# PSUM bank split of the attention phases (score, maxima and scratch banks) and the queue that carries the row-maximum DMA

A Trainium2 kernel in raw Bass, reviewed for correctness before it was run.

## The reference

~~~python
import numpy as np
import jax
import jax.numpy as jnp
def _softmax(x, axis=-1):
    return jax.nn.softmax(x, axis=axis)
def _gelu(x):
    return jax.nn.gelu(x, approximate=True)
def _silu(x):
    return jax.nn.silu(x)
def _sigmoid(x):
    return jax.nn.sigmoid(x)
def _layernorm(x, axis=-1, eps=1e-05):
    m = jnp.mean(x, axis=axis, keepdims=True)
    v = jnp.var(x, axis=axis, keepdims=True)
    return (x - m) / jnp.sqrt(v + eps)
def _scatter_add(tgt, idx, src, axis=0):
    return tgt.at[idx].add(src)
def _segment_sum(src, seg, n):
    return jax.ops.segment_sum(src, seg, n)
kernel_name = 'mk_seq_postln_d2_jaxref_r8_23d393'
def setup_inputs(seed: int=0):
    np.random.seed(seed)
    _w = jnp.asarray
    def _L0_attn_setup():
        import jax, jax.numpy as jnp
        import numpy as np
        import math
        N_HEAD = 16
        N_EMBD = 128
        HEAD_DIM = N_EMBD // N_HEAD
        ROPE_BASE = 10000.0
        def _rope_cos_sin(T, dh, dtype):
            inv_freq = 1.0 / ROPE_BASE ** (jnp.arange(0, dh, 2, dtype=jnp.float32) / dh)
            freqs = jnp.arange(T, dtype=jnp.float32)[:, None] * inv_freq[None, :]
            cos = jnp.repeat(jnp.cos(freqs), 2, axis=-1).astype(dtype)
            sin = jnp.repeat(jnp.sin(freqs), 2, axis=-1).astype(dtype)
            return (cos, sin)
        def _apply_rope(x, cos, sin):
            x_even = x[..., ::2]
            x_odd = x[..., 1::2]
            x_rot = jnp.stack((-x_odd, x_even), axis=-1).reshape(x.shape)
            return x * cos + x_rot * sin
        key = jax.random.key(seed)
        k1, k2, k3 = jax.random.split(key, 3)
        B, T, C = (2, 256, N_EMBD)
        x = jax.random.normal(k1, (B, T, C), dtype=jnp.float32)
        Wqkv = jax.random.normal(k2, (C, 3 * C), dtype=jnp.float32) * (1.0 / math.sqrt(C))
        Wproj = jax.random.normal(k3, (C, C), dtype=jnp.float32) * (1.0 / math.sqrt(C))
        return {'x': x, 'Wqkv': Wqkv, 'Wproj': Wproj}
    _L0_attn_in = _L0_attn_setup()
    def _L0_ffn_setup():
        import jax, jax.numpy as jnp
        import numpy as np
        import math
        D_MODEL = 128
        D_FF = 512
        NUM_EXPERTS = 8
        NUM_SHARED = 1
        E_ROUTED = NUM_EXPERTS - NUM_SHARED
        TOP_K = 2
        CAP_FACTOR = 1.25
        B, S = (4, 256)
        T = B * S
        CAPACITY = math.ceil(CAP_FACTOR * T * TOP_K / E_ROUTED)
        SHARED_SCALE = 1.0
        def _layernorm(x, g, b, eps=1e-05):
            mu = jnp.mean(x, axis=-1, keepdims=True)
            var = jnp.mean((x - mu) ** 2, axis=-1, keepdims=True)
            return (x - mu) * jax.lax.rsqrt(var + eps) * g + b
        key = jax.random.key(seed)
        ks = jax.random.split(key, 10)
        s = 0.02
        return {'x': jax.random.normal(ks[0], (B, S, D_MODEL), dtype=jnp.float32), 'ln_g': jnp.ones((D_MODEL,), jnp.float32), 'ln_b': jnp.zeros((D_MODEL,), jnp.float32), 'Wr': jax.random.normal(ks[1], (D_MODEL, E_ROUTED), jnp.float32) * s, 'W1': jax.random.normal(ks[2], (E_ROUTED, D_MODEL, D_FF), jnp.float32) * s, 'W3': jax.random.normal(ks[3], (E_ROUTED, D_MODEL, D_FF), jnp.float32) * s, 'W2': jax.random.normal(ks[4], (E_ROUTED, D_FF, D_MODEL), jnp.float32) * s, 'W1s': jax.random.normal(ks[5], (D_MODEL, D_FF), jnp.float32) * s, 'W3s': jax.random.normal(ks[6], (D_MODEL, D_FF), jnp.float32) * s, 'W2s': jax.random.normal(ks[7], (D_FF, D_MODEL), jnp.float32) * s}
    _L0_ffn_in = _L0_ffn_setup()
    def _L1_attn_setup():
        import jax, jax.numpy as jnp
        import numpy as np
        NUM_HEADS = 16
        def _rope_tables(seq_len, head_dim, dtype):
            pos = jnp.arange(seq_len, dtype=jnp.float32)
            inv = jnp.power(10000.0, -2.0 * jnp.arange(head_dim // 2, dtype=jnp.float32) / head_dim)
            ang = pos[:, None] * inv[None, :]
            cos = jnp.repeat(jnp.cos(ang), 2, axis=-1).astype(dtype)
            sin = jnp.repeat(jnp.sin(ang), 2, axis=-1).astype(dtype)
            return (cos[None, None], sin[None, None])
        def _rotate_half_interleaved(x):
            x2 = jnp.stack([-x[..., 1::2], x[..., ::2]], axis=-1)
            return x2.reshape(x.shape)
        key = jax.random.key(seed)
        k0, k1, k2, k3 = jax.random.split(key, 4)
        B, N, C = (2, 256, 128)
        s = 1.0 / np.sqrt(C)
        return {'x': jax.random.normal(k0, (B, N, C), dtype=jnp.float32), 'Wq': jax.random.normal(k1, (C, C), dtype=jnp.float32) * s, 'Wk': jax.random.normal(k2, (C, C), dtype=jnp.float32) * s, 'Wv': jax.random.normal(k3, (C, C), dtype=jnp.float32) * s}
    _L1_attn_in = _L1_attn_setup()
    def _L1_ffn_setup():
        import jax, jax.numpy as jnp
        import numpy as np
        D_IN, D_HID = (128, 512)
        def _ternary(key, shape):
            return jax.random.randint(key, shape, -1, 2).astype(jnp.float32)
        def _tlin(x, w, s):
            return jnp.einsum('bsi,oi->bso', x, w) * s
        key = jax.random.key(seed)
        ks = jax.random.split(key, 12)
        inv = lambda fan: 1.0 / np.sqrt(fan).astype(np.float32)
        return {'x': jax.random.normal(ks[0], (4, 256, D_IN), dtype=jnp.float32), 'w1_w': _ternary(ks[1], (D_HID, D_IN)), 'w1_s': jax.random.uniform(ks[2], (D_HID,), dtype=jnp.float32) * inv(D_IN), 'w2_w': _ternary(ks[3], (D_HID, D_IN)), 'w2_s': jax.random.uniform(ks[4], (D_HID,), dtype=jnp.float32) * inv(D_IN), 'h1_w': _ternary(ks[5], (D_HID, D_HID)), 'h1_s': jax.random.uniform(ks[6], (D_HID,), dtype=jnp.float32) * inv(D_HID), 'h2_w': _ternary(ks[7], (D_HID, D_HID)), 'h2_s': jax.random.uniform(ks[8], (D_HID,), dtype=jnp.float32) * inv(D_HID), 'w3_w': _ternary(ks[9], (D_IN, D_HID)), 'w3_s': jax.random.uniform(ks[10], (D_IN,), dtype=jnp.float32) * inv(D_HID)}
    _L1_ffn_in = _L1_ffn_setup()
    _d = {'L0_attn_x': _L0_attn_in['x'], 'L0_attn_Wqkv': _L0_attn_in['Wqkv'], 'L0_attn_Wproj': _L0_attn_in['Wproj'], 'L0_ffn_ln_g': _L0_ffn_in['ln_g'], 'L0_ffn_ln_b': _L0_ffn_in['ln_b'], 'L0_ffn_Wr': _L0_ffn_in['Wr'], 'L0_ffn_W1': _L0_ffn_in['W1'], 'L0_ffn_W3': _L0_ffn_in['W3'], 'L0_ffn_W2': _L0_ffn_in['W2'], 'L0_ffn_W1s': _L0_ffn_in['W1s'], 'L0_ffn_W3s': _L0_ffn_in['W3s'], 'L0_ffn_W2s': _L0_ffn_in['W2s'], 'L1_attn_Wq': _L1_attn_in['Wq'], 'L1_attn_Wk': _L1_attn_in['Wk'], 'L1_attn_Wv': _L1_attn_in['Wv'], 'L1_ffn_w1_w': _L1_ffn_in['w1_w'], 'L1_ffn_w1_s': _L1_ffn_in['w1_s'], 'L1_ffn_w2_w': _L1_ffn_in['w2_w'], 'L1_ffn_w2_s': _L1_ffn_in['w2_s'], 'L1_ffn_h1_w': _L1_ffn_in['h1_w'], 'L1_ffn_h1_s': _L1_ffn_in['h1_s'], 'L1_ffn_h2_w': _L1_ffn_in['h2_w'], 'L1_ffn_h2_s': _L1_ffn_in['h2_s'], 'L1_ffn_w3_w': _L1_ffn_in['w3_w'], 'L1_ffn_w3_s': _L1_ffn_in['w3_s']}
    _x0 = _d['L0_attn_x']
    _d['L0_attn_x'] = jax.random.normal(jax.random.fold_in(jax.random.key(seed), 1), (8, 512, 128), dtype=_x0.dtype)
    del _x0
    return _d
def reference(L0_attn_x, L0_attn_Wqkv, L0_attn_Wproj, L0_ffn_ln_g, L0_ffn_ln_b, L0_ffn_Wr, L0_ffn_W1, L0_ffn_W3, L0_ffn_W2, L0_ffn_W1s, L0_ffn_W3s, L0_ffn_W2s, L1_attn_Wq, L1_attn_Wk, L1_attn_Wv, L1_ffn_w1_w, L1_ffn_w1_s, L1_ffn_w2_w, L1_ffn_w2_s, L1_ffn_h1_w, L1_ffn_h1_s, L1_ffn_h2_w, L1_ffn_h2_s, L1_ffn_w3_w, L1_ffn_w3_s):
    def _L0_attn_ref(x, Wqkv, Wproj):
        import jax, jax.numpy as jnp
        import numpy as np
        import math
        N_HEAD = 16
        N_EMBD = 128
        HEAD_DIM = N_EMBD // N_HEAD
        ROPE_BASE = 10000.0
        def _rope_cos_sin(T, dh, dtype):
            inv_freq = 1.0 / ROPE_BASE ** (jnp.arange(0, dh, 2, dtype=jnp.float32) / dh)
            freqs = jnp.arange(T, dtype=jnp.float32)[:, None] * inv_freq[None, :]
            cos = jnp.repeat(jnp.cos(freqs), 2, axis=-1).astype(dtype)
            sin = jnp.repeat(jnp.sin(freqs), 2, axis=-1).astype(dtype)
            return (cos, sin)
        def _apply_rope(x, cos, sin):
            x_even = x[..., ::2]
            x_odd = x[..., 1::2]
            x_rot = jnp.stack((-x_odd, x_even), axis=-1).reshape(x.shape)
            return x * cos + x_rot * sin
        B, T, C = x.shape
        H, Dh = (N_HEAD, HEAD_DIM)
        qkv = x @ Wqkv
        q, k, v = jnp.split(qkv, 3, axis=-1)
        Q = q.reshape(B, T, H, Dh).transpose(0, 2, 1, 3)
        K = k.reshape(B, T, H, Dh).transpose(0, 2, 1, 3)
        V = v.reshape(B, T, H, Dh).transpose(0, 2, 1, 3)
        cos, sin = _rope_cos_sin(T, Dh, x.dtype)
        Q = _apply_rope(Q, cos, sin)
        K = _apply_rope(K, cos, sin)
        scores = jnp.einsum('bhqd,bhkd->bhqk', Q, K) / math.sqrt(Dh)
        causal = jnp.tril(jnp.ones((T, T), dtype=bool))
        scores = jnp.where(causal, scores, jnp.finfo(scores.dtype).min)
        attn = jax.nn.softmax(scores, axis=-1)
        y = jnp.einsum('bhqk,bhkd->bhqd', attn, V)
        y = y.transpose(0, 2, 1, 3).reshape(B, T, C)
        return y @ Wproj
    def _L0_ffn_ref(x, ln_g, ln_b, Wr, W1, W3, W2, W1s, W3s, W2s):
        import jax, jax.numpy as jnp
        import numpy as np
        import math
        D_MODEL = 128
        D_FF = 512
        NUM_EXPERTS = 8
        NUM_SHARED = 1
        E_ROUTED = NUM_EXPERTS - NUM_SHARED
        TOP_K = 2
        CAP_FACTOR = 1.25
        B, S = (4, 256)
        T = B * S
        CAPACITY = math.ceil(CAP_FACTOR * T * TOP_K / E_ROUTED)
        SHARED_SCALE = 1.0
        def _layernorm(x, g, b, eps=1e-05):
            mu = jnp.mean(x, axis=-1, keepdims=True)
            var = jnp.mean((x - mu) ** 2, axis=-1, keepdims=True)
            return (x - mu) * jax.lax.rsqrt(var + eps) * g + b
        Bx, Sx, D = x.shape
        Tn = Bx * Sx
        h = _layernorm(x, ln_g, ln_b).reshape(Tn, D)
        logits = h @ Wr
        top_vals, top_idx = jax.lax.top_k(logits, TOP_K)
        gates = jax.nn.softmax(top_vals, axis=-1)
        idx = top_idx.T.reshape(-1)
        gat = gates.T.reshape(-1)
        tok = jnp.tile(jnp.arange(Tn), TOP_K)
        onehot = jax.nn.one_hot(idx, E_ROUTED, dtype=jnp.int32)
        pos = jnp.sum(jnp.cumsum(onehot, axis=0) * onehot, axis=-1) - 1
        keep = pos < CAPACITY
        pos_c = jnp.where(keep, pos, CAPACITY)
        xe = jnp.zeros((E_ROUTED, CAPACITY, D), h.dtype).at[idx, pos_c].set(h[tok], mode='drop')
        a = jnp.einsum('ecd,edf->ecf', xe, W1)
        b = jnp.einsum('ecd,edf->ecf', xe, W3)
        ye = jnp.einsum('ecf,efd->ecd', jax.nn.silu(a) * b, W2)
        out_slots = ye[jnp.clip(idx, 0, E_ROUTED - 1), jnp.clip(pos_c, 0, CAPACITY - 1)]
        out_slots = out_slots * (gat * keep.astype(gat.dtype))[:, None]
        routed = jnp.zeros((Tn, D), h.dtype).at[tok].add(out_slots)
        shared = jax.nn.silu(h @ W1s) * (h @ W3s) @ W2s
        out = routed + SHARED_SCALE * shared
        return out.reshape(Bx, Sx, D)
    def _L1_attn_ref(x, Wq, Wk, Wv):
        import jax, jax.numpy as jnp
        import numpy as np
        NUM_HEADS = 16
        def _rope_tables(seq_len, head_dim, dtype):
            pos = jnp.arange(seq_len, dtype=jnp.float32)
            inv = jnp.power(10000.0, -2.0 * jnp.arange(head_dim // 2, dtype=jnp.float32) / head_dim)
            ang = pos[:, None] * inv[None, :]
            cos = jnp.repeat(jnp.cos(ang), 2, axis=-1).astype(dtype)
            sin = jnp.repeat(jnp.sin(ang), 2, axis=-1).astype(dtype)
            return (cos[None, None], sin[None, None])
        def _rotate_half_interleaved(x):
            x2 = jnp.stack([-x[..., 1::2], x[..., ::2]], axis=-1)
            return x2.reshape(x.shape)
        B, N, C = x.shape
        H = NUM_HEADS
        D = C // H
        scale = D ** (-0.5)
        def heads(y):
            return y.reshape(B, N, H, D).transpose(0, 2, 1, 3)
        q = heads(x @ Wq.T)
        k = heads(x @ Wk.T)
        v = heads(x @ Wv.T)
        cos, sin = _rope_tables(N, D, x.dtype)
        q = q * cos + _rotate_half_interleaved(q) * sin
        k = k * cos + _rotate_half_interleaved(k) * sin
        attn = jnp.einsum('bhnd,bhmd->bhnm', q, k) * scale
        attn = jax.nn.softmax(attn, axis=-1)
        out = jnp.einsum('bhnm,bhmd->bhnd', attn, v)
        return out.transpose(0, 2, 1, 3).reshape(B, N, C)
    def _L1_ffn_ref(x, w1_w, w1_s, w2_w, w2_s, h1_w, h1_s, h2_w, h2_s, w3_w, w3_s):
        import jax, jax.numpy as jnp
        import numpy as np
        D_IN, D_HID = (128, 512)
        def _ternary(key, shape):
            return jax.random.randint(key, shape, -1, 2).astype(jnp.float32)
        def _tlin(x, w, s):
            return jnp.einsum('bsi,oi->bso', x, w) * s
        h = jax.nn.silu(_tlin(x, w1_w, w1_s)) * _tlin(x, w2_w, w2_s)
        h = jax.nn.gelu(_tlin(h, h1_w, h1_s), approximate=False)
        h = jax.nn.gelu(_tlin(h, h2_w, h2_s), approximate=False)
        return _tlin(h, w3_w, w3_s)
    x = L0_attn_x
    x = _layernorm(x + _L0_attn_ref(x, L0_attn_Wqkv, L0_attn_Wproj), axis=-1)
    x = _layernorm(x + _L0_ffn_ref(x, L0_ffn_ln_g, L0_ffn_ln_b, L0_ffn_Wr, L0_ffn_W1, L0_ffn_W3, L0_ffn_W2, L0_ffn_W1s, L0_ffn_W3s, L0_ffn_W2s), axis=-1)
    x = _layernorm(x + _L1_attn_ref(x, L1_attn_Wq, L1_attn_Wk, L1_attn_Wv), axis=-1)
    x = _layernorm(x + _L1_ffn_ref(x, L1_ffn_w1_w, L1_ffn_w1_s, L1_ffn_w2_w, L1_ffn_w2_s, L1_ffn_h1_w, L1_ffn_h1_s, L1_ffn_h2_w, L1_ffn_h2_s, L1_ffn_w3_w, L1_ffn_w3_s), axis=-1)
    return x
_drawn_inputs = setup_inputs
def setup_inputs(seed=0):
    import zlib
    import numpy as np
    out = dict(_drawn_inputs(seed))
    spreads = {'L0_ffn_ln_g': (1.0, 0.6), 'L0_ffn_ln_b': (0.0, 0.8)}
    factors = {'L0_ffn_Wr': 8.0,
     'L0_ffn_W1': 8.0,
     'L0_ffn_W3': 8.0,
     'L0_ffn_W2': 8.0,
     'L0_ffn_W1s': 4.341,
     'L0_ffn_W3s': 4.288,
     'L0_ffn_W2s': 4.293,
     'L1_ffn_w1_w': 8.0,
     'L1_ffn_w1_s': 8.0,
     'L1_ffn_w2_w': 8.0,
     'L1_ffn_w2_s': 8.0,
     'L1_ffn_h1_w': 8.0,
     'L1_ffn_h1_s': 8.0,
     'L1_ffn_h2_w': 8.0,
     'L1_ffn_h2_s': 8.0,
     'L1_ffn_w3_w': 8.0,
     'L1_ffn_w3_s': 8.0}
    for name, (base, spread) in spreads.items():
        noise = np.random.default_rng([zlib.crc32(name.encode()), seed]).standard_normal(out[name].shape)
        drawn = base * np.exp(spread * noise) if base else spread * noise
        out[name] = jnp.asarray(drawn.astype(out[name].dtype))
    for name, factor in factors.items():
        out[name] = (out[name] * factor).astype(out[name].dtype)
    return out
~~~

## The kernel before

This version passed the check below.

Parts that the change does not touch are left out, as marked.

~~~python
import concourse.bass as bass
from concourse import mybir
from contextlib import ExitStack
F32 = mybir.dt.float32
BF16 = mybir.dt.bfloat16
F32R = mybir.dt.float32r
ALU = mybir.AluOpType
ACT = mybir.ActivationFunctionType
AX = mybir.AxisListType
P = 128
C = 128
B, T = 8, 512
QT = T // P
NT = B * QT
H, D = 16, 8
HG = 4
NG = H // HG
PARTS = 3
QUAD = 32
KROWS = 3 * D
SWAP = [(i + QUAD // 2) % QUAD for i in range(QUAD)]
VW = 32
EPS = 1e-5
NEWTON = 3
def by_itself(eng, sem):
    eng.sem_inc(sem, 1)
def layernorm_phase(dve, out, src, stats, mv, rs, tmp, sem, n, phase, past=None):
# ... lines 28 to 47 left out
    elif phase < 5 + 3 * NEWTON:
        k, part = divmod(phase - 5, 3)
        if part == 0:
            dve.tensor_tensor(t, y, y, ALU.mult).then_inc(sem, 1)
# ... lines 52 to 60 left out
LN_PHASES = 6 + 3 * NEWTON
LN_DONE = [QT, 2 * QT, 2 * QT + 1, 2 * QT + 3, 2 * QT + 4] + [2 * QT + 5 + k for k in range(3 * NEWTON)] + \
          [3 * QT + 4 + 3 * NEWTON]
LN_STEPS = LN_DONE[-1]
def layernorm(dve, out, src, stats, mv, rs, tmp, sem, n, past):
    for phase in range(LN_PHASES):
        layernorm_phase(dve, out, src, stats, mv, rs, tmp, sem, n, phase, past)
def layernorm_scales(dve, src, stats, mv, rs, shift, tmp, sem, n, past, tiles):
    var, y, half, t = (tmp[:, i, :] for i in range(4))
    I32 = mybir.dt.int32
    base = n * scale_steps(tiles)
    def wait(done):
        dve.wait_ge(sem, base + done)
    by_itself(dve, past)
    for i in range(tiles):
        dve.bn_stats(stats[:, i, :], src[:, i, :]).then_inc(sem, 1)
    wait(tiles)
    by_itself(dve, past)
    for i in range(tiles):
        dve.bn_aggr(mv[:, i, :], stats[:, i, :]).then_inc(sem, 1)
    wait(2 * tiles)
    dve.tensor_scalar(var, mv[:, :, 1], EPS, None, ALU.add).then_inc(sem, 1)
    dve.tensor_scalar(half, mv[:, :, 1], EPS, -0.5, ALU.add, ALU.mult).then_inc(sem, 1)
    wait(2 * tiles + 1)
    dve.tensor_scalar(t.bitcast(I32), var.bitcast(I32), 1, None, ALU.arith_shift_right).then_inc(sem, 1)
    wait(2 * tiles + 3)
    dve.tensor_scalar(y.bitcast(I32), t.bitcast(I32), -1.0, float(0x5F3759DF), ALU.mult, ALU.add).then_inc(sem, 1)
    for k in range(NEWTON):
        wait(2 * tiles + 4 + 3 * k)
        dve.tensor_tensor(t, y, y, ALU.mult).then_inc(sem, 1)
        wait(2 * tiles + 5 + 3 * k)
        dve.tensor_tensor(t, t, half, ALU.mult).then_inc(sem, 1)
        wait(2 * tiles + 6 + 3 * k)
        dve.scalar_tensor_tensor(rs if k == NEWTON - 1 else y, t, 1.5, y, ALU.add, ALU.mult).then_inc(sem, 1)
    wait(2 * tiles + 4 + 3 * NEWTON)
    dve.scalar_tensor_tensor(shift, mv[:, :, 0], -1.0, rs, ALU.mult, ALU.mult).then_inc(sem, 1)
def scale_steps(tiles):
    return 2 * tiles + 5 + 3 * NEWTON
def after(eng, sem, count):
    if count > 0:
        eng.wait_ge(sem, count)
class Shapes:
    def __init__(self, causal):
        if causal:
            self.score = [[(0, 0, T)], [(1, 0, T - P), (3, T - P, P)], [(2, 0, T - 2 * P)]]
            self.maxima = [[(3, 0, T)], [(2, 0, T - P), (0, T - P, P)], [(1, 0, T - 2 * P)]]
            self.values = {9: [(0, 0, 0)], 11: [(0, 0, 1)], 1: [(1, 1, 0), (1, 1, 1)], 3: [(1, 3, 0), (1, 3, 1)],
                           5: [(1, 2, 0), (1, 2, 1)]}
            self.order = [0, 1, 3, 2]
            self.out_at = 6
            self.small = {3: "maxT", 9: "norm"}
            self.large = {(0, 11): ("yT", -1), (1, 5): ("proj", -1), (1, 11): ("v", 1), (2, 5): ("xT", 2),
                          (2, 11): ("k", 2), (3, 7): ("q", 2)}
        else:
            self.score = [[(j, 0, T)] for j in range(QT)]
            self.maxima = [[(i, 0, T)] for i in range(QT)]
            self.values = {7: [(0, 0, 0)], 9: [(0, 0, 1)], 11: [(0, 1, 0)], 13: [(0, 1, 1)], 15: [(0, 2, 0)],
                           1: [(1, 2, 1)], 3: [(1, 3, 0)], 5: [(1, 3, 1)]}
            self.order = [0, 1, 2, 3]
            self.out_at = 5
            self.small = {1: "maxT", 11: "norm"}
            self.large = {(0, 15): ("v", 1), (2, 7): ("xT", 2), (2, 15): ("k", 2), (3, 7): ("q", 2)}
        self.tiles = len(self.score)
        self.units = self.tiles * HG
        self.tile_of = {j: k for k, pieces in enumerate(self.score) for j, _, _ in pieces}
        self.piece_of = {j: (col, w) for pieces in self.score for j, col, w in pieces}
    def values_done(self, n, j):
        return n * QT + self.order.index(j) + 1
    def tile_free(self, n, k):
        return max(self.values_done(n, j) for j, _, _ in self.score[k])
    def jobs(self, n, step):
        b, t = divmod(n, NG)
        out = []
        if step in self.small:
            name = self.small[step]
            if name == "maxT" and n + 1 < B * NG:
                out.append((name, n + 1))
            if name == "norm" and n > 0:
                out.append((name, n - 1))
        if (t, step) in self.large:
            name, ahead = self.large[t, step]
            if 0 <= b + ahead < B:
                out.append((name, b + ahead))
        return out
    def behind(self, n, u, lag):
        at = n * self.units + u - lag
        return self.jobs(*divmod(at, self.units)) if at >= 0 else []
    def ring(self, start, end, banks):
        order = start + [job for n in range(B * NG) for step in range(self.units) for job in self.jobs(n, step)] + end
        assert len(set(order)) == len(order)
        return {job: (i % banks, order[i - banks] if i >= banks else None) for i, job in enumerate(order)}
class AttentionSemaphores:
    def __init__(self, nc, ctx):
        def sem(name):
            return ctx.enter_context(nc.semaphore("a_" + name))
        small = ("xT", "k", "q", "v", "maxT", "norm", "yT", "proj")
        self.ones, self.vinit = sem("ones"), sem("vinit")
        self.load = [sem(f"load{b}") for b in range(B)]
        self.score, self.exp = sem("score"), sem("exp")
        self.max, self.mx = sem("max"), sem("mx")
        self.mask = sem("mask")
        self.pv, self.oT = sem("pv"), sem("oT")
        self.made = {n: sem("made_" + n) for n in small}
        self.read = {n: sem("read_" + n) for n in small}
        self.swap = {n: sem("swap_" + n) for n in "kq"}
        self.turn = {n: sem("turn_" + n) for n in "kq"}
        self.hi = {n: sem("hi_" + n) for n in "kq"}
        self.lo = {n: sem("lo_" + n) for n in "kq"}
        self.kst = [sem(f"kst{r}") for r in range(2)]
        self.qst = [sem(f"qst{r}") for r in range(2)]
        self.mst = sem("mst")
        self.den = sem("den")
        self.res = sem("res")
        self.ln = sem("ln")
    def clear(self, sp):
        sp.sem_clear(range(self.ones.num, self.ln.num + 1))
def attention(nc, sems, x, x_dram, ident, maskw, weights, wproj, cos, sin, tag, ahead=None):
    causal = maskw is not None
    sh = Shapes(causal)
    U = sh.units
    G = B * NG
    SB, MB, XB = 3, 3, 1
    START = [("xT", 0), ("k", 0), ("q", 0), ("v", 0), ("xT", 1), ("k", 1), ("q", 1), ("maxT", 0)]
    END = [("norm", G - 1)] + ([("yT", B - 1), ("proj", B - 1)] if causal else [])
    place = sh.ring(START, END, XB)
    with ExitStack() as ctx:
        def psum(name, shape, dt=F32):
            return ctx.enter_context(nc.psum_tensor(tag + name, shape, dt))
        def sbuf(name, shape, dt=F32):
            return ctx.enter_context(nc.sbuf_tensor(tag + name, shape, dt))
        qst = [sbuf(f"qst{r}", [P, NG, T], F32R) for r in range(2)]
        kst = [sbuf(f"kst{r}", [P, NG, T], F32R) for r in range(2)]
        vst = [sbuf(f"vst{r}", [P, QT, H, VW]) for r in range(2)]
        prob = [sbuf(f"prob{k}", [P, HG, T]) for k in range(sh.tiles)]
        xT = sbuf("xT", [C, T])
        raw = {n: sbuf("raw_" + n, [C, T]) for n in "kq"}
        rot = {n: sbuf("rot_" + n, [C, T]) for n in "kq"}
        full = {n: sbuf("full_" + n, [C, T]) for n in "kq"}
        hi = {n: sbuf("hi_" + n, [C, T], F32R) for n in "kq"}
        lo = {n: sbuf("lo_" + n, [C, T], F32R) for n in "kq"}
        mx = [sbuf(f"mx{i}", [P, P]) for i in range(2)]
        mrow = [sbuf(f"mrow{i}", [HG * QT, P], F32R) for i in range(2)]
        junk = [sbuf(f"junk{i}", [P, T]) for i in range(MB)] if causal else None
        oT = sbuf("oT", [P, T])
        rden = sbuf("rden", [P, QT, HG])
        y = sbuf("y", [P, QT, C])
        yT = sbuf("yT", [C, T]) if causal else None
        stats = sbuf("stats", [P, QT, 6])
        mv = sbuf("mv", [P, QT, 2])
        lntmp = sbuf("lntmp", [P, 4, QT])
        rs = sbuf("rs", [P, QT])
        ps_s = [psum(f"ps_s{i}", [P, T]) for i in range(SB)]
        ps_m = [psum(f"ps_m{i}", [P, T]) for i in range(MB)]
        ps_o = psum("ps_o", [P, T])
        ps_j = [psum(f"ps_x{i}", [P, T]) for i in range(XB)]
        s_ones, s_vinit, s_load = sems.ones, sems.vinit, sems.load
        s_score, s_exp, s_max, s_mx, s_mask, s_pv, s_oT = (sems.score, sems.exp, sems.max, sems.mx, sems.mask, sems.pv,
                                                           sems.oT)
        s_made, s_read, s_swap, s_turn, s_hi, s_lo = sems.made, sems.read, sems.swap, sems.turn, sems.hi, sems.lo
        s_kst, s_qst, s_mst, s_den, s_res, s_ln = sems.kst, sems.qst, sems.mst, sems.den, sems.res, sems.ln
        STACK = 3 * HG * 16
        def stacked(b):
            return (b // 2 + 1) * STACK
        with nc.Block() as block:
            @block.sync
            def _(sp):
                def stack(b):
                    r = b % 2
                    if b >= 2:
                        sp.wait_ge(s_score, (b - 1) * NG * U)
                    for name, dst, s_dst, hi_rows, lo_rows in (("k", kst[r], s_kst[r], (D, 2 * D), (0,)),
                                                               ("q", qst[r], s_qst[r], (0, D), (2 * D,))):
                        sp.wait_ge(s_hi[name], b + 1)
                        for i in range(HG):
                            for row in hi_rows:
                                sp.dma_start(dst[QUAD * i + row:QUAD * i + row + D, :, :].bitcast(F32),
                                             hi[name][QUAD * i:QUAD * i + QUAD, :].bitcast(F32)).then_inc(s_dst, 16)
                        sp.wait_ge(s_lo[name], b + 1)
                        for i in range(HG):
                            for row in lo_rows:
                                sp.dma_start(dst[QUAD * i + row:QUAD * i + row + D, :, :].bitcast(F32),
                                             lo[name][QUAD * i:QUAD * i + QUAD, :].bitcast(F32)).then_inc(s_dst, 16)
                def max_row(n):
                    b, t = divmod(n, NG)
                    sp.wait_ge(s_read["maxT"], n + 1)
                    sp.dma_start(qst[b % 2][KROWS:P:QUAD, t, :].bitcast(F32).rearrange("i (j q) -> i j q", j=QT),
                                 mrow[n % 2][:, :].bitcast(F32)).then_inc(s_mst, 16)
                if causal:
                    for b in range(B):
                        sp.dma_start(x[:, QT * b:QT * b + QT, :], x_dram[b]).then_inc(s_load[b], 16)
                sp.wait_ge(s_ones, 2)
                stack(0)
                max_row(0)
                if ahead is not None:
                    ahead(sp)
                for n in range(G):
                    if n + 1 < G:
                        max_row(n + 1)
                    if n % NG == 0 and n // NG + 1 < B:
                        stack(n // NG + 1)
            def rope(eng, b, name, step):
                if step == 0:
                    eng.wait_ge(s_swap[name], b + 1)
                    eng.tensor_tensor(rot[name][:, :], rot[name][:, :], sin[:, :], ALU.mult).then_inc(s_turn[name], 1)
                elif step == 1:
                    eng.wait_ge(s_read[name], b + 1)
                    eng.tensor_tensor(full[name][:, :], raw[name][:, :], cos[:, :], ALU.mult).then_inc(s_turn[name], 1)
                elif step == 2:
                    if b > 0:
                        eng.wait_ge((s_kst if name == "k" else s_qst)[(b - 1) % 2], stacked(b - 1))
                    eng.wait_ge(s_turn[name], 3 * b + 2)
                    eng.tensor_tensor(hi[name][:, :], full[name][:, :], rot[name][:, :], ALU.add).then_inc(s_hi[name], 1)
                elif step == 3:
                    eng.wait_ge(s_hi[name], b + 1)
                    eng.tensor_tensor(full[name][:, :], full[name][:, :], rot[name][:, :], ALU.add).then_inc(s_turn[name], 1)
                else:
                    eng.wait_ge(s_turn[name], 3 * b + 3)
                    eng.tensor_tensor(lo[name][:, :], full[name][:, :], hi[name][:, :].bitcast(F32), ALU.subtract)\
                        .then_inc(s_lo[name], 1)
            @block.gpsimd
            def _(pool):
                for r in range(2):
                    pool.memset(kst[r][:, :, :].bitcast(F32), 1.0).then_inc(s_ones, 1)
                for step in range(5):
                    rope(pool, 0, "k", step)
                for name in "kq":
                    for step in range(5):
                        rope(pool, 1, name, step)
                def hide(n, j):
                    k, (col, _) = sh.tile_of[j], sh.piece_of[j]
                    pool.wait_ge(s_exp, n * U + (k + 1) * HG)
                    diag = prob[k][:, :, col:col + P]
                    pool.affine_select(out=diag, in_=diag, compare_op=ALU.is_ge, fill=0.0, base=0,
                                       pattern=[[0, HG], [1, P]], channel_multiplier=-1).then_inc(s_mask, 1)
                for n in range(G):
                    b, t = divmod(n, NG)
                    name, batch = ("k", b + 2) if t == 3 else ("q", b + 1)
                    busy = (t == 3 and b + 2 < B) or (t == 0 and 2 <= b + 1 < B)
                    if causal:
                        hide(n, 0)
                    for step in (0, 1):
                        if busy:
                            rope(pool, batch, name, step)
                    if causal:
                        hide(n, 1)
                        hide(n, 3)
                    for step in (2, 3, 4):
                        if busy:
                            rope(pool, batch, name, step)
                    if causal:
                        hide(n, 2)
            @block.scalar
            def _(act):
                def read_out(name, n):
                    act.wait_ge(s_made[name], n + 1)
                    ps_x = ps_j[place[name, n][0]]
                    if name == "xT":
                        if n:
                            act.wait_ge(s_made["v"], n)
                        ins = act.activation(xT[:, :], ps_x[:, :], ACT.Copy)
                    elif name in "kq":
                        if n:
                            act.wait_ge(s_swap[name], n)
                            act.wait_ge(s_turn[name], 3 * n)
                        ins = act.activation(raw[name][:, :], ps_x[:, :], ACT.Copy)
                    elif name == "v":
                        if n < 2:
                            act.wait_ge(s_vinit, 4)
                        else:
                            act.wait_ge(s_pv, (n - 1) * NG * QT)
                        ins = act.activation(vst[n % 2][:, :, :, 0:D],
                                             ps_x[:, :].rearrange("p (j h d) -> p j h d", j=QT, h=H), ACT.Copy)
                    elif name == "maxT":
                        if n >= 2:
                            act.wait_ge(s_mst, (n - 1) * 16)
                        ins = act.activation(mrow[n % 2][:, :], ps_x[0:HG * QT, 0:P], ACT.Copy, scale=-1.0)
                    else:
                        assert name == "yT"
                        if n:
                            act.wait_ge(s_made["proj"], n)
                        ins = act.activation(yT[:, :], ps_x[:, :], ACT.Copy)
                    ins.then_inc(s_read[name], 1)
                def exponentials(n, u):
                    k, i = divmod(u, HG)
                    g = n * U + u
                    w = sum(w for _, _, w in sh.score[k])
                    act.wait_ge(s_score, g + 1)
                    if i == 0 and n:
                        act.wait_ge(s_pv, sh.tile_free(n - 1, k))
                    act.activation(prob[k][:, i, 0:w], ps_s[g % SB][:, 0:w], ACT.Exp, scale=float(D) ** -0.5)\
                        .then_inc(s_exp, 1)
                def out_read(n):
                    act.wait_ge(s_pv, (n + 1) * QT)
                    if n:
                        act.wait_ge(s_made["norm"], n)
                    act.activation(oT[:, :], ps_o[:, :], ACT.Copy).then_inc(s_oT, 1)
                for name, n in START:
                    read_out(name, n)
                for n in range(G):
                    for u in range(U):
                        exponentials(n, u)
                        if u == sh.out_at and n:
                            out_read(n - 1)
                        for name, m in sh.behind(n, u, 1):
                            if name not in ("norm", "proj"):
                                read_out(name, m)
                out_read(G - 1)
                if causal:
                    read_out("yT", B - 1)
            @block.tensor
            def _(pe):
                def warm(n, u):
                    g = n * U + u + 1
                    r, t = min(n + 1, G - 1) // NG % 2, min(n + 1, G - 1) % NG
                    after(pe, s_exp, g - SB + 1)
                    for i in range(HG):
                        pe.matmul(ps_s[g % SB][VW * i:VW * i + VW, 0:2 * P], kst[r][:, t, VW * i:VW * i + VW].bitcast(F32),
                                  kst[r][:, t, 0:2 * P].bitcast(F32), start=True, stop=True)
                def job(name, n):
                    slot, before = place[name, n]
                    ps_x = ps_j[slot]
                    if before is not None:
                        pe.wait_ge(s_read[before[0]], before[1] + 1)
                    if name == "xT":
                        if causal:
                            pe.wait_ge(s_load[n], 16)
                        for i in range(QT):
                            last = pe.transpose(ps_x[:, P * i:P * i + P], x[:, QT * n + i, :], ident[:, :])
                    elif name in "kq":
                        pe.wait_ge(s_read["xT"], n + 1)
                        last = pe.matmul(ps_x[:, :], weights[name][:, :], xT[:, :], start=True, stop=True)
                    elif name == "v":
                        for i in range(QT):
                            last = pe.matmul(ps_x[:, P * i:P * i + P], xT[:, P * i:P * i + P], weights["v"][:, :],
                                             start=True, stop=True)
                    elif name == "maxT":
                        pe.wait_ge(s_mx, (n + 1) * U)
                        last = pe.transpose(ps_x[:, 0:P], mx[n % 2][:, :], ident[:, :])
                    elif name == "norm":
                        pe.wait_ge(s_oT, n + 1)
                        for i in range(QT):
                            last = pe.transpose(ps_x[:, P * i:P * i + P], oT[:, P * i:P * i + P], ident[:, :])
                    elif name == "yT":
                        pe.wait_ge(s_read["norm"], (n + 1) * NG)
                        for i in range(QT):
                            last = pe.transpose(ps_x[:, P * i:P * i + P], y[:, i, :], ident[:, :])
                    else:
                        assert name == "proj"
                        pe.wait_ge(s_read["yT"], n + 1)
                        for i in range(QT):
                            last = pe.matmul(ps_x[:, P * i:P * i + P], yT[:, P * i:P * i + P], wproj[:, :],
                                             start=True, stop=True)
                    last.then_inc(s_made[name], 1)
                def scores(n, u):
                    b, t = divmod(n, NG)
                    r, (k, i), g = b % 2, divmod(u, HG), n * U + u
                    if u == 0:
                        pe.wait_ge(s_mst, (n + 1) * 16)
                    after(pe, s_exp, g - SB + 1)
                    lo_row, end = QUAD * i, QUAD * i + KROWS + 1
                    for j, col, w in sh.score[k]:
                        last = pe.matmul(ps_s[g % SB][:, col:col + w], kst[r][lo_row:end, t, P * j:P * j + P],
                                         qst[r][lo_row:end, t, T - w:T], start=True, stop=True)
                    last.then_inc(s_score, 1)
                def maxima(n, u):
                    b, t = divmod(n, NG)
                    r, (k, i), g = b % 2, divmod(u, HG), n * U + u
                    if u == 0 and t == 0:
                        pe.wait_ge(s_kst[r], stacked(b))
                        pe.wait_ge(s_qst[r], stacked(b))
                    i = (i + 2) % HG
                    after(pe, s_mx, g - MB + 1)
                    lo_row, end = QUAD * i, QUAD * i + KROWS
                    for j, col, w in sh.maxima[k]:
                        last = pe.matmul(ps_m[g % MB][:, col:col + w], qst[r][lo_row:end, t, P * j:P * j + P],
                                         kst[r][lo_row:end, t, 0:w], start=True, stop=True)
                    last.then_inc(s_max, 1)
                def values(n, j, half):
                    b, t = divmod(n, NG)
                    k, (col, w) = sh.tile_of[j], sh.piece_of[j]
                    if causal:
                        pe.wait_ge(s_mask, sh.values_done(n, j))
                    else:
                        pe.wait_ge(s_exp, n * U + (k + 1) * HG)
                    if j == 0 and half == 0:
                        after(pe, s_oT, n)
                        if t == 0:
                            pe.wait_ge(s_read["v"], b + 1)
                    cut = w // 2 if w > P else w
                    at, w = (0, cut) if half == 0 else (cut, w - cut)
                    if w == 0:
                        return
                    end = T - sh.piece_of[j][1] + at + w
                    for i in range(HG):
                        last = pe.matmul(ps_o[VW * i:VW * i + VW, end - w:end], vst[b % 2][:, j, HG * t + i, :],
                                         prob[k][:, i, col + at:col + at + w], start=(j == 0 and half == 0), stop=(j == sh.order[-1] and end == T))
                    if end == T:
                        last.then_inc(s_pv, 1)
                for name, n in START[:-1]:
                    job(name, n)
                for u in range(U):
                    maxima(0, u)
                for u in range(U):
                    maxima(1, u)
                    if u == 3:
                        job("maxT", 0)
                for n in range(G):
                    for u in range(U):
# ... lines 469 to 485 left out
            def _(dve):
                def reduce_unit(n, u):
                    k, i = divmod(u, HG)
                    i = (i + 2) % HG
                    g = n * U + u
                    if u == 0 and n >= 2:
                        dve.wait_ge(s_made["maxT"], n - 1)
                    dve.wait_ge(s_max, g + 1)
                    bank = ps_m[g % MB]
                    for j, col, w in sh.maxima[k]:
                        out = mx[n % 2][:, QT * i + j:QT * i + j + 1]
                        if causal:
                            ins = dve.tensor_tensor_reduce(junk[g % MB][:, col:col + w], bank[:, col:col + w], maskw[:, T - w:T], 1.0, -3.0e38,
                                                           ALU.add, ALU.max, out)
                        else:
                            ins = dve.reduce_max(out, bank[:, col:col + w], AX.X)
                    ins.then_inc(s_mx, 1)
                def swap(name, b):
                    dve.wait_ge(s_read[name], b + 1)
                    if b:
                        dve.wait_ge(s_lo[name], b)
                    dve.stream_shuffle(rot[name][:, :], raw[name][:, :], SWAP).then_inc(s_swap[name], 1)
                def norm(n):
                    b, t = divmod(n, NG)
                    heads = ps_j[place["norm", n][0]][:, :].rearrange("p (i h v) -> p i h v", i=QT, h=HG)
                    dve.wait_ge(s_made["norm"], n + 1)
                    after(dve, s_read["norm"], n)
                    if causal and t == 0 and b:
                        dve.wait_ge(s_made["yT"], b)
                    dve.reciprocal(rden[:, :, :], heads[:, :, :, D]).then_inc(s_den, 1)
                    dve.wait_ge(s_den, n + 1)
                    dve.tensor_tensor(y[:, :, t * HG * D:(t + 1) * HG * D].rearrange("p i (h d) -> p i h d", h=HG),
                                      heads[:, :, :, 0:D],
                                      rden[:, :, :].unsqueeze(3).to_broadcast([P, QT, HG, D]),
                                      ALU.mult).then_inc(s_read["norm"], 1)
                def residual(b):
                    xb = x[:, QT * b:QT * b + QT, :]
                    if causal:
                        dve.wait_ge(s_made["proj"], b + 1)
                        add = ps_j[place["proj", b][0]]
                        dve.tensor_tensor(xb, xb, add[:, :].rearrange("p (i c) -> p i c", i=QT), ALU.add)\
                            .then_inc(s_read["proj"], 1)
                    else:
                        dve.wait_ge(s_read["norm"], (b + 1) * NG)
                        dve.tensor_tensor(xb, xb, y[:, :, :], ALU.add).then_inc(s_res, 1)
                def ln_phase(b, phase):
                    if phase == 0:
                        dve.wait_ge(s_read["proj"] if causal else s_res, b + 1)
                    layernorm_phase(dve, x[:, QT * b:QT * b + QT, :], x[:, QT * b:QT * b + QT, :], stats, mv, rs, lntmp,
                                    s_ln, b, phase)
# ... lines 536 to 550 left out
                for n in range(G):
                    b, t = divmod(n, NG)
                    for u in range(U):
                        if n + 2 < G:
# ... lines 555 to 575 left out
FF = 512
FB = FF // P
E = 7
CAPACITY = 366
ET = 3
SLOTS = ET * P
ST = E * ET
TOP = 2
TC = TOP * NT
TOKENS = NT * P
ROWS_ALL = TOKENS + ET * P
PAY = 3 + PARTS
PAIR = 2 * QT
AHEAD = 3
BEFORE = 6
def moe_ffn(nc, x, ident, dram, done, tag="f0"):
    with ExitStack() as ctx:
        def psum(name, shape, dt=F32):
            return ctx.enter_context(nc.psum_tensor(tag + name, shape, dt))
        def sbuf(name, shape, dt=F32):
            return ctx.enter_context(nc.sbuf_tensor(tag + name, shape, dt))
        def sem(name):
            return ctx.enter_context(nc.semaphore(tag + name))
# ... lines 599 to 703 left out
        CONSTS = 10
        U_EXP = BEFORE * FB
        U_END = U_EXP + E * FB
        UNITS = U_END + (B - BEFORE) * FB
# ... lines 708 to 1266 left out
RT_HOT = 12
RT_DIFF = 13
RT_PAY = 54
RT_SLOT = 55
RT_STEPS = 61
FF = 512
FB = FF // P
class DenseWeights:
    SHAPES = {"w1": [P, FB, C], "w2": [P, FB, C], "h1": [P, FB, FF], "h2": [P, FB, FF], "w3": [P, 1, FF]}
    def __init__(self, nc, ctx, dram, tag="f1w_"):
        self.nc, self.dram = nc, dram
        self.raw = {w: ctx.enter_context(nc.sbuf_tensor(tag + w, shape, F32)) for w, shape in self.SHAPES.items()}
        self.scale = {w: ctx.enter_context(nc.sbuf_tensor(tag + w + "s", shape[:2], F32))
                      for w, shape in self.SHAPES.items()}
        self.sem = ctx.enter_context(nc.semaphore(tag + "loaded"))
# ... lines 1282 to 1287 left out
def dense_ffn(nc, x, ident, weights, out_rows, tag="f1"):
    with ExitStack() as ctx:
        def psum(name, shape, dt=F32):
            return ctx.enter_context(nc.psum_tensor(tag + name, shape, dt))
        def sbuf(name, shape, dt=F32):
            return ctx.enter_context(nc.sbuf_tensor(tag + name, shape, dt))
        def sem(name):
            return ctx.enter_context(nc.semaphore(tag + name))
# ... lines 1296 to 1345 left out
        TURNS = [("w1", [(0, o) for o in range(FB)]), ("w2", [(0, o) for o in range(FB)])] + \
# ... lines 1347 to 1596 left out
def prologue(nc, ident, maskw, wqkv, heads0, wq1, heads1, wproj, wproj_dram, cos, sin, angles):
    with ExitStack() as ctx:
        def sbuf(name, shape, dt=F32):
            return ctx.enter_context(nc.sbuf_tensor("pre_" + name, shape, dt))
        def sem(name):
            return ctx.enter_context(nc.semaphore("pre_" + name))
        w0 = sbuf("w0", [C, 3 * C])
        w1 = [sbuf("w1" + n, [C, C]) for n in "qkv"]
        ps_w = [ctx.enter_context(nc.psum_tensor(f"pre_ps{i}", [P, C], F32)) for i in range(3)]
# ... lines 1606 to 1610 left out
        with nc.Block() as block:
# ... lines 1612 to 1619 left out
            def _(act):
                for table, angle in ((cos, angles[0]), (sin, angles[1])):
                    halves = angle.rearrange("(pair odd) c -> odd pair c", odd=2)
                    for i in range(HG):
                        for odd in range(2):
                            row = QUAD * i + QUAD // 2 * odd
                            act.dma_start(table[row:row + QUAD // 2, :],
                                          halves[odd].unsqueeze(1).to_broadcast([D // 2, NG, T])).then_inc(s_x, 16)
                act.wait_ge(s_x, 4 * HG * 16)
            @block.gpsimd
# ... lines 1630 to 1645 left out
            def _(dve):
                def columns(out, name, src):
                    to = out[name][:, :].rearrange("c (i odd pair t) -> c t i pair odd", i=HG, odd=2, pair=D // 2)
                    of = src.rearrange("c (t i pair odd) -> c t i pair odd", t=NG, i=HG, odd=2)
                    for t in range(NG):
                        dve.tensor_copy(to[:, t], of[:, t]).then_inc(s_done, 1)
                dve.wait_ge(s_w, 5 * 16)
# ... lines 1653 to 1658 left out
                dve.tensor_copy(heads1["v"][:, :], ps_w[2][:, :]).then_inc(s_done, 1)
                dve.wait_ge(s_done, 4 * NG + 2)
class BatchRows:
    def __init__(self, array):
# ... lines 1663 to 1667 left out
def transformer(nc, ins, angles, normed, acc, out):
    with ExitStack() as ctx:
        def sbuf(name, shape, dt=F32):
            return ctx.enter_context(nc.sbuf_tensor(name, shape, dt))
# ... lines 1672 to 1679 left out
        with nc.sbuf_tensor("maskw", [P, T], F32) as maskw:
# ... lines 1681 to 1690 left out
_INS = ['L0_attn_x', 'L0_attn_Wqkv', 'L0_attn_Wproj', 'L0_ffn_ln_g', 'L0_ffn_ln_b', 'L0_ffn_Wr', 'L0_ffn_W1',
# ... lines 1692 to 1694 left out
def kernel(**inputs):
# ... lines 1696 to 1701 left out
    def put(name, a):
        arrays[f"in_{name}_dram"] = a
        return nc.dram_tensor(f"in_{name}_dram", a.shape, _mybir.dt.from_np(a.dtype), kind="ExternalInput").ap()
# ... lines 1705 to 1707 left out
    angle = (_np.arange(T, dtype=_np.float32)[:, None] * inv[None, :]).astype(_np.float32)
    angles = [put(name, _np.ascontiguousarray(_np.stack(pair, axis=-1).reshape(T, D).T.astype(_np.float32)))
              for name, pair in (("cos", (_np.cos(angle),) * 2), ("sin", (-_np.sin(angle), _np.sin(angle))))]
    out = nc.dram_tensor("out_0_dram", (B, T, C), F32, kind="ExternalOutput").ap()
    normed = nc.dram_tensor("normed_rows_dram", (ROWS_ALL, C), F32, kind="Internal").ap()
    acc = nc.dram_tensor("expert_sums_dram", (ROWS_ALL, C), F32, kind="Internal").ap()
# ... lines 1714 to 1717 left out
~~~

## The change

The attention phases give one bank each back from the score and maxima rings and use a second scratch bank. Transposes, projections and normalisation results can then be produced while the previous one is still being read. The small DMA that places the negated row maxima into the stacked query operand moves from the sync queue to the scalar queue, directly behind the activation that produces its source. The sync queue is then left with batch loads, operand stacking and the `ahead(sp)` loads, and a stack no longer queues behind a row-maximum transfer.

~~~diff
--- before.py
+++ after.py
@@ -178,9 +178,9 @@
     causal = maskw is not None
     sh = Shapes(causal)
     U = sh.units
     G = B * NG
-    SB, MB, XB = 3, 3, 1
+    SB, MB, XB = 2, 2, 2
     START = [("xT", 0), ("k", 0), ("q", 0), ("v", 0), ("xT", 1), ("k", 1), ("q", 1), ("maxT", 0)]
     END = [("norm", G - 1)] + ([("yT", B - 1), ("proj", B - 1)] if causal else [])
     place = sh.ring(START, END, XB)
     with ExitStack() as ctx:
@@ -239,26 +239,17 @@
                         for i in range(HG):
                             for row in lo_rows:
                                 sp.dma_start(dst[QUAD * i + row:QUAD * i + row + D, :, :].bitcast(F32),
                                              lo[name][QUAD * i:QUAD * i + QUAD, :].bitcast(F32)).then_inc(s_dst, 16)
-                def max_row(n):
-                    b, t = divmod(n, NG)
-                    sp.wait_ge(s_read["maxT"], n + 1)
-                    sp.dma_start(qst[b % 2][KROWS:P:QUAD, t, :].bitcast(F32).rearrange("i (j q) -> i j q", j=QT),
-                                 mrow[n % 2][:, :].bitcast(F32)).then_inc(s_mst, 16)
                 if causal:
                     for b in range(B):
                         sp.dma_start(x[:, QT * b:QT * b + QT, :], x_dram[b]).then_inc(s_load[b], 16)
                 sp.wait_ge(s_ones, 2)
                 stack(0)
-                max_row(0)
                 if ahead is not None:
                     ahead(sp)
-                for n in range(G):
-                    if n + 1 < G:
-                        max_row(n + 1)
-                    if n % NG == 0 and n // NG + 1 < B:
-                        stack(n // NG + 1)
+                for b in range(1, B):
+                    stack(b)
             def rope(eng, b, name, step):
                 if step == 0:
                     eng.wait_ge(s_swap[name], b + 1)
                     eng.tensor_tensor(rot[name][:, :], rot[name][:, :], sin[:, :], ALU.mult).then_inc(s_turn[name], 1)
@@ -339,8 +330,13 @@
                         if n:
                             act.wait_ge(s_made["proj"], n)
                         ins = act.activation(yT[:, :], ps_x[:, :], ACT.Copy)
                     ins.then_inc(s_read[name], 1)
+                    if name == "maxT":
+                        b, t = divmod(n, NG)
+                        act.wait_ge(s_read["maxT"], n + 1)
+                        act.dma_start(qst[b % 2][KROWS:P:QUAD, t, :].bitcast(F32).rearrange("i (j q) -> i j q", j=QT),
+                                      mrow[n % 2][:, :].bitcast(F32)).then_inc(s_mst, 16)
                 def exponentials(n, u):
                     k, i = divmod(u, HG)
                     g = n * U + u
                     w = sum(w for _, _, w in sh.score[k])
~~~

## The check

The check is the build for the chip, then a run in the instruction-level simulator with its race detector on. The run must end, and the outputs must be finite and agree with the reference within bounds. The ways it can end:

A. it passes
B. a data race: two accesses to the same memory (SBUF, PSUM or DRAM) that nothing orders, a PSUM bank conflict among them
C. a semaphore race: a wait that different increments can meet, or an increment or clear that is not ordered with a wait and can change what the wait sees
D. deadlock or hang: instructions wait on each other for ever, whether the build finds the cycle, the simulator stops, or the run times out
E. NaN or inf turns up in an output or on the way
F. wrong values: finite, but they differ from the reference by more than the check allows
G. a read of memory that was never written or still holds another tile's data, or an access out of bounds
H. the build refuses the kernel: no space, an operand or instruction that the hardware rules do not allow, or a check of the builder such as low-precision accumulation
I. the chip stops the program with an error

## The review, before the run

**PSUM space.** `SB, MB, XB = 2, 2, 2` plus `ps_o` makes 7 tensors of [128, 512] fp32, one bank each, where there were 8. `junk` shrinks with MB.

**Scratch ring.** `ring` gives job i slot i % 2 and predecessor i-2, and `job` waits on `s_read[before[0]]`. START becomes xT0/0, k0/1, q0/0, v0/1, xT1/0, k1/1, q1/0, maxT0/1. Readers use the same `place`. PE no longer waits for job i-1 to be read, so each SBUF dependency needs its own wait:
- `xT`: k and q wait `s_read["xT"]`. v follows them on PE. The overwrite waits `s_made["v"]`, and v is the last reader of each batch in both job tables.
- `raw`: guarded by `s_swap` and `s_turn` at 3n.
- `mx`: PE waits `s_mx` at (n+1)·U, and DVE waits `s_made["maxT"]` before reuse.
- `oT`, `y`, `yT`: explicit `s_oT`, `s_made["norm"]`, `s_read["norm"]`, `s_made["yT"]`, `s_read["yT"]` and `s_made["proj"]`.
- `vst`: waits `s_pv` at (n-1)·NG·QT.

None of these relied on the single slot.

**Score ring at 2.** `scores` for unit g waits for `s_exp` ≥ g-1, so unit g-2 has been read. `warm` uses the next unit's bank under the same formula.

For deadlock, the values that each exponential needs must already be issued:
- Causal: exp(n,0) needs values from step 11 of n-1, exp(n,4) from step 3, exp(n,8) from step 5. `out_read` after unit 6 needs step 5.
- Non-causal: exp 0, 4, 8 and 12 need steps 9 and 13 of n-1, then 1 and 5 of n. `out_read` after unit 5 needs values of unit 5, which wait only on the previous group's exponentials.

ACT reads a job one unit late, and jobs are at least two units apart. PE therefore never waits on a read that needs a later score.

**Maxima ring at 2.** PE waits `s_mx` ≥ g-1, so reduction g-2 is complete. That also covers `junk[g % 2]`. DVE work after a reduction needs PE only as far as units PE can still reach.

**Row-maximum DMA on ACT.**
- Source: the activation increments `s_read["maxT"]`, then ACT waits for n+1 before `dma_start`. The read of `mrow` is ordered after the write.
- Reuse of `mrow[n % 2]`: `s_mst` ≥ (n-1)·16 covers DMA n-2.
- Shared semaphore: the Trainium skill's DMA page warns that two DMAs in flight on one semaphore can satisfy a wait early. Here `scores(n, 0)` waits `s_mst` ≥ (n+1)·16 before PE makes maxT(n+1) at step 3 (causal) or 1. DMA n has landed before DMA n+1 is issued.
- Destination: row 24 of each quadrant of `qst[b % 2]`. Its last readers, the scores of group n-8, precede maxT(n) on PE. Stacking writes rows 0–23 only.
- ACT only waits on its own increment and does not wait for the transfer, so no new cycle appears. The last transfer is covered by PE's wait for G·16.

**Sync queue.** `stack(b)` lost its position behind `max_row`. Its own guards suffice: `s_score` ≥ (b-1)·NG·U covers every score of batch b-2, and the maxima and warm reads of that batch are earlier on PE. `s_hi` and `s_lo` guard the sources, and pool waits `stacked(b-1)` before rewriting them. Each stack adds 12·16 = 192 per operand, equal to `STACK`. `stack(1)` now starts earlier, into memory ordered by `s_ones`.

**Layout and numerics.** The access patterns of the moved DMA are unchanged. ACT already issues DMAs in the prologue. No arithmetic changes.

**Least trusted place.** The PE loop body and the DVE loop body are omitted. If PE issued scores further ahead than one unit, the two-bank ring could close a cycle. The visible prefix issues no scores, and `warm` targets exactly unit g+1, so this looks unlikely.

Chances: A 87, B 4, C 2, D 4, E 0.5, F 1, G 0.5, H 1, I 0.
Forecast: A

## The result

The version passed the check. It also gave the right result on a Trainium2 chip.

## Which parts matter

Each of these was run through the same check:

- the change without its part at lines 182 to 182 (from `SB, MB, XB = 3, 3, 1`) of the kernel before: passed the check
- the change without its part at lines 243 to 247 (from `def max_row(n):`) of the kernel before: passed the check
- the change without its part at lines 343 to 343 (from `def exponentials(n, u):`) of the kernel before: deadlocked ("DeadlockException: Deadlock detected! / simulate(): machine quiescent with 57 timeline(s) still parked — deadlock: /   core 0 I-19606: parked on DeviceAcquire { device: Engine { engine: DVE, component: WAIT_STAGE }, role: OTHER, parts: DeviceParts { mask: 65535, mode: 0 } }")

## Why

The change passed the check and gave the right result on a chip. Two questions decide why. One is whether every bank and buffer is still guarded after the rings changed size. The other is whether the moved DMA kept its producer, its consumers and its counts.

**Bank count.** `SB, MB, XB = 2, 2, 2` and `ps_o` make seven [128, 512] fp32 tensors, and each fills one 2 KiB bank. A partition has eight. Raising XB to 2 with SB and MB left at 3 would need nine, which do not fit (not run). The run that put `SB, MB, XB = 3, 3, 1` back beside the moved DMA also passed, so the moved DMA does not depend on the new bank split. No run had the new bank split with the DMA still on the sync queue.

**Ring formulas.** The guards are written in terms of the depth. `after(pe, s_exp, g - SB + 1)` with SB = 2 waits for g-1 exponentials, so units up to g-2 have left bank g % 2. `after(pe, s_mx, g - MB + 1)` does the same for the maxima. `warm` uses the index of the next unit in both the bank and the wait. `ring` takes `order[i - banks]` as predecessor, so the scratch slots follow XB. A literal 3 left in any of these waits would have released a bank one unit too early (not run).

**Scratch depth 2.** PE no longer waits for the job just before. Anything that had relied on that wait would have lost its order. The SBUF buffers behind the scratch banks carry their own waits: `act.wait_ge(s_made["v"], n)` for `xT`, `s_swap` and `s_turn` for `raw`, `pe.wait_ge(s_read["yT"], n + 1)` before the projection, and `act.wait_ge(s_made["norm"], n)` for `oT`.

**The moved DMA.** On ACT it sits behind `act.wait_ge(s_read["maxT"], n + 1)`, which the activation that writes `mrow` increments. Program order on one queue would not show that the activation's write is complete. Without the wait the DMA could read old rows (not run). Its destination is row 24 of each quadrant, while stacking writes rows 0 to 23. The scores of group n-8, the last readers, come earlier on PE than the transpose for maxT(n).

**Counts on `s_mst`.** There is one increment of 16 per group. `pe.wait_ge(s_mst, (n + 1) * 16)` in `scores` keeps DMA n+1 from being issued before DMA n has landed, because PE makes maxT(n+1) later, at step 3 or 1 of group n. A shared semaphore therefore does no harm here.

**What the left-out parts show.** Without the ACT part, nothing issues the DMA, because the sync calls stay removed. In code order PE runs its prefix, including `job("maxT", 0)`, and then reaches the `s_mst` wait in `scores(0, 0)`. No printed instruction is left that increments `s_mst`, so that wait has no holder that could release it. The message names an instruction parked on acquiring the DVE's wait stage. That fits a DVE wait ahead of it on PE work that never comes, but the message does not say which wait it is.

The run that restored lines 243 to 247 brought back only the definition of `max_row`. The calls `max_row(0)` and `max_row(n + 1)` were still gone, so its pass says nothing about issuing the DMA from both queues.

**Not settled.** The PE loop body and part of the DVE loop body are not printed, so the order of scores, maxima, values and jobs within a unit cannot be read; the tables in `Shapes` give only the unit of each job and value. No run shows a change of speed.

## On a chip

The version did give the right result on a Trainium2 chip. The Trainium skill's page "PSUM — Partial Sum Buffer" says that colliding reads can return wrong data near the edge of the overlap even without the error being raised. A clean run therefore does not replace the bank waits, and those rest on the code.

## The review in hindsight

The forecast was right. The step that decided it was going through the SBUF buffers behind the scratch banks one by one after noting that "PE no longer waits for job i-1 to be read", and naming a wait for each. The depth of the scratch ring was a place where an order could vanish without any wait being edited. The sync queue was another place where an order could vanish, because `stack(b)` lost its position behind `max_row` and its wait.

The second deciding step was the count on `s_mst`: "DMA n has landed before DMA n+1 is issued". It closes the shared-semaphore doubt with a wait in `scores` instead of with queue order. The deadlock in the run without the ACT part agrees with this DMA being the only source of `s_mst`, though the message does not name that semaphore.

The least trusted place, the loop order on PE, was named fairly. The two-bank rings completed in the full change; no run had them with the DMA still on the sync queue.

## What to carry to other kernels

When ring depths change, check that every bank index and every wait is computed from the depth. Then list the buffers that were protected only because a shallower ring made the producer wait, and find a wait of their own for each. When a DMA moves to another queue, check at the new place: a wait on the producer's completion, an order after the last readers of the destination, the same number of increments per trip, exactly one issuer, and that no new cycle appears. The run without the new issuer deadlocked, because the old calls were gone and nothing else raised the semaphore.
